# A change to a kernel

A Trainium2 kernel in raw Bass for eight cores. Each change is traced through the code before it is run; then its result is given, and at the end why.

## The inputs

The reference program's inputs, by name, type and shape, before any split over the cores:

~~~text
L0_attn_hidden_states: float32 [8, 512, 128]
L0_attn_Wq: float32 [128, 128]
L0_attn_bq: float32 [128]
L0_attn_Wk: float32 [128, 128]
L0_attn_bk: float32 [128]
L0_attn_Wv: float32 [128, 128]
L0_attn_bv: float32 [128]
L0_attn_Wo: float32 [128, 128]
L0_attn_bo: float32 [128]
L0_attn_dist_emb: float32 [73, 8]
L0_ffn_Win: float32 [128, 64]
L0_ffn_bin_: float32 [64]
L0_ffn_W1: float32 [64, 16]
L0_ffn_b1: float32 [64, 16]
L0_ffn_W2: float32 [64, 16]
L0_ffn_b2: float32 [64]
L0_ffn_Wout: float32 [64, 128]
L0_ffn_bout: float32 [128]
~~~

## The kernel

This version passes the check below.

~~~python
from contextlib import ExitStack
import numpy as np
import concourse.bass as bass
from concourse import mybir
from concourse.bass_utils import run_bass_kernel_spmd
F32 = mybir.dt.float32
F16 = mybir.dt.float16
ALU = mybir.AluOpType
ACT = mybir.ActivationFunctionType
AX_X = mybir.AxisListType.X
NCORES = 8
L, H = 512, 128
NH, D = 16, 8
LEFT, RIGHT = 64, 8
NPOS = LEFT + RIGHT + 1
M, INNER = 64, 16
P = 128
LT = L // P
LN_EPS = 1e-5
SCALE = float(D) ** -0.5
VW = 16
GQ = 16
NPAIR = L // GQ
HG = NH // 2
CH = 64
NCH = L // CH
GC = CH // GQ
BQ = 32
NEXP = NCH * LT
J = 4
NBLK = L // J
CB = CH // J
PARTS = 4
MROW = 3 * 2 * D
RBEG = GQ + RIGHT
RTILE = P
KR, KL = 0, L - RBEG
KW = KL + L
KT0 = RTILE - RBEG
TW = KW - KT0
TL = L - RTILE
YOFF = P + LEFT - J
YL = YOFF + P
YROFF = -J
YR = P + J
YLEN = YL + YR
E_WQ, E_WK, E_ID, E_COL = 0, H, 2 * H, 3 * H
COL_BQ, COL_BK, COL_EL, COL_ER, COL_BIN, COL_B2, COL_BV = range(7)
NCOL = 7
E_M4 = E_COL + NCOL
E_M8 = E_M4 + J
E_TL, E_TR, E_LO, E_NLO = (E_M8 + HG + n for n in range(4))
E_END = E_M8 + HG + 4
L_WV, L_WO, L_WIN, L_WOUT = 0, H, 2 * H, 2 * H + M
L_ROW = L_WOUT + 2 * H
L_W1 = L_ROW + 2 * H
L_B1, L_W2 = L_W1 + INNER, L_W1 + 2 * INNER
L_END = L_W1 + 3 * INNER
Q_BANK, K_BANK = 0, 1
B0 = 3
O_BANK = 7
AHEAD = 7
VSTEP = AHEAD + LT + 1
SUMS, TURN, OUT = range(3)
def events():
    ev = []
    for lt in range(LT):
        done = VSTEP + 2 * LT * lt + LT
        ev += [(done + 1, SUMS, lt), (done + 2, TURN, lt), (done + 3, OUT, lt)]
    return ev
EVENTS = events()
NSTEP = EVENTS[-1][0] + 1
def row_chunk(k):
    if k == NPAIR - 1:
        return NCH - 1
    return k // GC - 1 if k % GC == 0 and GC <= k < NPAIR else None
def ring_banks(k):
    return [0, 1, 2] + ([O_BANK] if k <= VSTEP - 2 else []) + ([B0 + 2, B0 + 3] if k <= AHEAD - 2 else [])
def ring_plan():
    order = [2, 0, O_BANK, 1, B0 + 2, B0 + 3]
    user, plan = {}, {}
    for k in range(NPAIR):
        for who in [("max", 2 * k), ("max", 2 * k + 1)] + ([("row", row_chunk(k))] if row_chunk(k) is not None else []):
            bank = next(b for b in order if b in ring_banks(k))
            plan[who] = bank, user.get(bank)
            user[bank] = who
            order.remove(bank)
            order.append(bank)
    return plan, user
PLAN, _ = ring_plan()
def last_user(banks, before):
    return max(n for (what, n), (bank, _) in PLAN.items() if what == "max" and bank in banks and n < 2 * before)
def in_band(rt, first, n):
    lt = first // P
    if rt == lt:
        return True
    if rt < lt:
        return rt * P + P - 1 > first - LEFT
    return rt * P < first + n - 1 + RIGHT
def build(nc, x, early, late, toep_raw, out):
    q_d = [nc.dram_tensor(f"q_heads_{n}", [2, 4, 2, D, L], F16, kind="Internal").ap() for n in ("hi", "lo")]
    k_d = [nc.dram_tensor(f"keys_{n}", [2, 4, 2 * D, TW], F16, kind="Internal").ap() for n in ("hi", "lo")]
    with ExitStack() as ctx:
        def sb(name, shape, dt=F32):
            return ctx.enter_context(nc.sbuf_tensor(name, shape, dt))
        def pb(name, shape):
            return ctx.enter_context(nc.psum_tensor(name, shape, F32))
        def sem(name):
            return ctx.enter_context(nc.semaphore(name))
        base = sb("base", [P, LT, H])
        ew = sb("ew", [P, E_END])
        lw = sb("lw", [P, L_END])
        traw = sb("traw", [P, YLEN])
        toep = sb("toep", [P, YLEN], F16)
        tlow = sb("tlow", [P, YLEN], F16)
        colc = sb("colc", [P, 5])
        stats = sb("stats", [P, LT, 6])
        mv = sb("mv", [P, LT, 2])
        var = sb("var", [P, LT])
        std = sb("std", [P, LT])
        tmp = sb("tmp", [P, 3, LT])
        rstd = sb("rstd", [P, LT])
        warm = sb("warm", [P, 2])
        xn = sb("xn", [P, LT, H])
        xT = sb("xT", [P, L])
        qnh = sb("qnh", [P, L], F16)
        qnl = sb("qnl", [P, L], F16)
        kh = sb("kh", [P, KW], F16)
        kl = sb("kl", [P, TW], F16)
        bqc = sb("bqc", [P, NH, NBLK], F16)
        bq3 = sb("bq3", [P, NBLK, NH, J], F16)
        m4h = sb("m4h", [P, J], F16)
        qjh = sb("qjh", [P, J, NBLK], F16)
        qjl = sb("qjl", [P, J, NBLK], F16)
        ident16 = sb("ident16", [P, P], F16)
        sel = sb("sel", [P, 2, NH, PARTS, D], F16)
        bd = sb("bd", [P, NPAIR, GQ // J, HG, J], F16)
        kst = sb("kst", [P, 4, TW], F16)
        qbd = sb("qbd", [P, 4, 2, L], F16)
        vrow = sb("vrow", [P, LT, NH, VW])
        prob = sb("prob", [P, 2, LT, P // BQ, NH, BQ])
        osb = sb("osb", [P, L])
        rden = sb("rden", [P, NH])
        onorm = sb("onorm", [P, NH, D])
        oT = sb("oT", [P, P])
        mcol = sb("mcol", [P, NCH, 2, 2, GC // 2], F16)
        mrow = sb("mrow", [GC, 2, 2 * P], F16)
        rows = sb("rows", [P, H])
        s_in = sb("s_in", [P, L // 2])
        relu = sb("relu", [P, INNER, L // 2])
        gT = sb("gT", [P, L // 2])
        ps = pb("ps", [P, 8, L])
        ps_b, ps_o = ps[:, B0:B0 + 4], ps[:, O_BANK]
        ident = ew[:, E_ID:E_ID + P]
        def col(n):
            return ew[:, E_COL + n:E_COL + n + 1]
        d_x, d_early, d_late, d_toep = sem("d_x"), sem("d_early"), sem("d_late"), sem("d_toep")
        d_kst, d_qbd = sem("d_kst"), sem("d_qbd")
        d_q, d_k = ([sem(f"{n}_{x}") for x in ("hi", "lo")] for n in ("d_q", "d_k"))
        c_stats, c_var, c_rstd, c_col, c_xn = sem("c_stats"), sem("c_var"), sem("c_rstd"), sem("c_col"), sem("c_xn")
        t_full, c_xTa, c_xTd = sem("t_full"), sem("c_xTa"), sem("c_xTd")
        q_full, k_full, v_full, s_full, b_sel = sem("q_full"), sem("k_full"), sem("v_full"), sem("s_full"), sem("b_sel")
        c_qn, c_qnl, c_qjl, c_kh, c_kl, c_toep, c_toepl = (sem(n) for n in ("c_qn", "c_qnl", "c_qjl", "c_kh", "c_kl", "c_toep", "c_toepl"))
        c_sel, c_bqc, h_turn, c_id = sem("c_sel"), sem("c_bqc"), sem("h_turn"), sem("c_id")
        c_v, c_s, c_base, c_rows, c_m4 = sem("c_v"), sem("c_s"), sem("c_base"), sem("c_rows"), sem("c_m4")
        c_qj, c_bd, c_qbd0, c_kst0, c_po = sem("c_qj"), sem("c_bd"), sem("c_qbd0"), sem("c_kst0"), sem("c_po")
        c_bq0, c_bqp = sem("c_bq0"), sem("c_bqp")
        a_full, a_free, b_full, e_done = sem("a_full"), sem("a_free"), sem("b_full"), sem("e_done")
        p_done, o_free, s_rec = sem("p_done"), sem("o_free"), sem("s_rec")
        w_full, w_free, o_full, o_ev = sem("w_full"), sem("w_free"), sem("o_full"), sem("o_ev")
        r_full, g_step, d_out = sem("r_full"), sem("g_step"), sem("d_out")
        d_m = [sem("d_m0"), sem("d_m1")]
        NQDMA = 12
        NG = 10
        NBD = 5
        def load_diagonal(eng, a, x):
            for g in range(2):
                for r in range(2):
                    row = 64 * g + 2 * D * a + D * r
                    eng.dma_start(qbd[row:row + D, :, r], q_d[x][g, :, r].rearrange("s d q -> d s q")).then_inc(d_qbd, 16)
        def load_keys(eng, a, x):
            for g in range(2):
                row = 64 * g + 2 * D * a
                eng.dma_start(kst[row:row + 2 * D], k_d[x][g].rearrange("s r k -> r s k")).then_inc(d_kst, 16)
        def spread_head(op, h):
            return op(bd[:, :, :, h].rearrange("p u b j -> p (u b) j"), qnh[:].rearrange("p (b j) -> p b j", j=J), ew[:, E_M8 + h:E_M8 + h + 1], None, ALU.mult)
        with nc.Block() as block:
            @block.sync
            def _(sp):
                sp.dma_start(base[:], x.rearrange("(t p) f -> p t f", p=P)).then_inc(d_x, 16)
                sp.dma_start(traw[:], toep_raw).then_inc(d_toep, 16)
                sp.dma_start(lw[:], late).then_inc(d_late, 16)
                sp.wait_ge(c_qn, 1)
                sp.dma_start(q_d[0].rearrange("g s r d q -> (g s r d) q"), qnh[:]).then_inc(d_q[0], 16)
                sp.wait_ge(c_qnl, 1)
                sp.dma_start(q_d[1].rearrange("g s r d q -> (g s r d) q"), qnl[:]).then_inc(d_q[1], 16)
                sp.wait_ge(d_q[0], 16)
                sp.wait_ge(c_qbd0, 1)
                load_diagonal(sp, 0, 0)
                load_diagonal(sp, 1, 0)
                sp.wait_ge(d_q[1], 16)
                load_diagonal(sp, 2, 1)
                for c in range(NCH):
                    sp.wait_ge(w_free, c + 1)
                    for u in range(2):
                        dst = bass.AP(qbd, MROW * 8 * L + CH * c + 2 * GQ * u, [[64 * 8 * L, 2], [L, HG], [1, 2 * GQ]])
                        src = bass.AP(mrow, (u * 2 + c % 2) * 2 * P, [[2 * 4 * P, 2], [2 * GQ, HG], [1, 2 * GQ]])
                        sp.dma_start(dst, src).then_inc(d_m[c % 2], 16)
                for n in range(LT):
                    sp.wait_ge(o_ev, 3 * n + 3)
                    sp.dma_start(out[n * P:(n + 1) * P], base[:, n]).then_inc(d_out, 16)
                sp.wait_ge(d_out, 16 * LT)
            @block.gpsimd
            def _(pool):
                ones = float(np.array([0x3C003C00], np.uint32).view(np.float32)[0])
                nc.gpsimd.memset(kst[:].rearrange("p s k -> p (s k)").bitcast(F32), ones).then_inc(c_kst0, 1)
                nc.gpsimd.memset(sel[:].rearrange("p x h a d -> p (x h a d)").bitcast(F32), 0.0).then_inc(c_sel, 1)
                nc.gpsimd.memset(qbd[:].rearrange("p s r q -> p (s r q)").bitcast(F32), 0.0).then_inc(c_qbd0, 1)
                pool.wait_ge(d_early, 16)
                nc.gpsimd.tensor_copy(m4h[:], ew[:, E_M4:E_M4 + J]).then_inc(c_m4, 1)
                nc.gpsimd.tensor_copy(ident16[:], ident).then_inc(c_id, 1)
                pool.wait_ge(c_sel, 1)
                for x, a in ((0, 0), (0, 1), (1, 2)):
                    nc.gpsimd.tensor_copy(sel[:, x, :, a], ident.rearrange("p (h d) -> p h d", d=D)).then_inc(c_sel, 1)
                pool.wait_ge(d_late, 16)
                nc.gpsimd.tensor_tensor(rows[:], lw[:, L_ROW:L_ROW + H], lw[:, L_ROW + H:L_ROW + 2 * H], ALU.add).then_inc(c_rows, 1)
                pool.wait_ge(c_m4, 1)
                pool.wait_ge(c_bqc, 4)
                for n in range(1, NCH):
                    for first in (CB * n, CB * n + 8):
                        b = slice(first, first + 8)
                        shape = [P, 8, NH, J]
                        nc.gpsimd.tensor_tensor(bq3[:, b], bqc[:, :, b].rearrange("p h b -> p b h").unsqueeze(3).broadcast_to(shape),
                                                m4h[:].unsqueeze(1).unsqueeze(1).broadcast_to(shape), ALU.mult).then_inc(c_bqp, 1)
                w2 = lw[:, L_W2:L_W2 + INNER].unsqueeze(2).broadcast_to([P, INNER, L // 2])
                n = 0
                for first in (0, INNER // 2):
                    pool.wait_ge(r_full, first + INNER // 2)
                    half = relu[:, first:first + INNER // 2]
                    nc.gpsimd.tensor_tensor(half, half, w2[:, first:first + INNER // 2], ALU.mult).then_inc(g_step, 1)
                    n += 1
                    for m in (4, 2, 1):
                        pool.wait_ge(g_step, n)
                        nc.gpsimd.tensor_tensor(half[:, 0:m], half[:, 0:m], half[:, m:2 * m], ALU.add).then_inc(g_step, 1)
                        n += 1
                    if first == 0:
                        pool.wait_ge(g_step, n)
                        nc.gpsimd.tensor_scalar(relu[:, 0], relu[:, 0], 1.0, col(COL_B2), ALU.mult, ALU.add).then_inc(g_step, 1)
                        n += 1
                pool.wait_ge(g_step, n)
                nc.gpsimd.tensor_tensor(gT[:], relu[:, 0], relu[:, INNER // 2], ALU.add).then_inc(g_step, 1)
                pool.wait_ge(c_xn, LT)
                pool.wait_ge(c_rows, 1)
                nc.gpsimd.tensor_tensor(base[:], base[:], rows[:].unsqueeze(1).broadcast_to([P, LT, H]), ALU.add).then_inc(c_base, 1)
            @block.tensor
            def _(pe):
                def wait_bank(before):
                    if before:
                        what, n = before
                        pe.wait_ge(a_free if what == "max" else w_free, n + 1)
                def max_pair(p):
                    order = []
                    for n, s in enumerate((1, 0)):
                        bank, before = PLAN["max", 2 * p + n]
                        order.append((s, bank))
                        wait_bank(before)
                    if p % GC == 0 and p > 0:
                        pe.wait_ge(c_bqp, 2 * (p // GC))
                    c1 = min(L, GQ * p + RBEG)
                    for k0, k1, off in ((0, c1, KL), (c1, L, KR - RBEG)):
                        if k1 > k0:
                            for s, bank in order[::-1]:
                                rows64 = slice(64 * s, 64 * s + 64)
                                w = bd[rows64, p].rearrange("p b h j -> p (b h j)")
                                nc.tensor.matmul(ps[:, bank, k0:k1], w, kh[rows64, off + k0:off + k1], start=(k0 == 0), stop=True,
                                                 skip_group_check=True, tile_position=(64 * s, 0))
                    for s, bank in order:
                        for b in range(GQ // J):
                            q0 = GQ * p + J * b
                            k0 = max(0, q0 - LEFT)
                            y = k0 - q0 + YOFF
                            m = nc.tensor.matmul(ps[32 * b:32 * b + 32, bank, k0:c1], bq3[:, q0 // J, HG * s:HG * s + HG].rearrange("p h j -> p (h j)"),
                                                 toep[:, y:y + c1 - k0], start=False, stop=True, skip_group_check=True,
                                                 tile_position=(0, 32 * b))
                        m.then_inc(a_full, 1)
                n_turn = [0]
                def exp_unit(i):
                    c, rt = i // LT, i % LT
                    lt = c * CH // P
                    k0 = RTILE * (rt - 1) if rt > lt else TL + P * rt
                    y0 = YL + P * rt + YROFF if rt > lt else P * rt + YOFF
                    if i >= 2:
                        pe.wait_ge(e_done, i - 1)
                    if i == 1:
                        pe.wait_ge(a_free, last_user((B0 + 2, B0 + 3), NPAIR) + 1)
                    if rt == 0:
                        pe.wait_ge(d_m[c % 2], 16 * 2 * (c // 2 + 1))
                    q0, bank = CH * c, 2 * (i % 2)
                    blocks = [q for q in range(q0, q0 + CH, J) if in_band(rt, q, J)]
                    if not blocks:
                        for s in range(4):
                            for g in range(2):
                                rows64 = slice(64 * g, 64 * g + 64)
                                m = nc.tensor.matmul(ps_b[:, bank + g, 2 * CH * s:2 * CH * (s + 1)].rearrange("p (r q) -> p r q", r=2),
                                                     kst[rows64, s, k0:k0 + P], qbd[rows64, s, :, q0:q0 + CH],
                                                     start=(s == 0), stop=True, skip_group_check=True, tile_position=(64 * g, 0))
                    else:
                        banks = [ps_b[:, bank + n].rearrange("p (h q) -> p h q", q=BQ) for n in range(2)]
                        n_turn[0] += 1
                        for turn in range(2):
                            if turn:
                                pe.wait_ge(h_turn, n_turn[0])
                            for s in range(4):
                                for g in range(2):
                                    n = (g + turn) % 2
                                    rows64, h = slice(64 * g, 64 * g + 64), 8 * g + 2 * s
                                    m = nc.tensor.matmul(banks[n][:, h:h + 2], kst[rows64, s, k0:k0 + P], qbd[rows64, s, :, q0 + BQ * n:q0 + BQ * (n + 1)],
                                                         start=(turn == 0 and s == 0), stop=True, skip_group_check=True, tile_position=(64 * g, 0))
                            if not turn:
                                m.then_inc(h_turn, 1)
                            for q in blocks[turn * len(blocks) // 2:(turn + 1) * len(blocks) // 2]:
                                n, at = (q - q0) // BQ, q % BQ
                                m = nc.tensor.matmul(banks[n][:, :, at:at + J], toep[:, y0 - q:y0 - q + P], bq3[:, q // J],
                                                     start=False, stop=True, skip_group_check=True)
                    m.then_inc(b_full, 1)
                def values(lt, rt):
                    if rt == 0:
                        if lt:
                            pe.wait_ge(o_ev, 3 * lt)
                        else:
                            pe.wait_ge(a_free, last_user((O_BANK,), NPAIR) + 1)
                    pe.wait_ge(e_done, LT * (2 * lt + 1) + rt + 1)
                    for h in range(NH):
                        m = nc.tensor.matmul(ps_o[32 * (h % 4):32 * (h % 4) + VW, h // 4 * P:(h // 4 + 1) * P], vrow[:, rt, h],
                                             prob[:, lt % 2, rt, :, h], start=(rt == 0 and h < 4), stop=(rt == LT - 1),
                                             skip_group_check=True, tile_position=(0, 32 * (h % 4)))
                    m.then_inc(p_done, 1)
                def row(c):
                    bank, before = PLAN["row", c]
                    wait_bank(before)
                    pe.wait_ge(a_free, 2 * GC * (c + 1))
                    for n in range(2):
                        m = nc.tensor.matmul(ps[0:GC, bank, n * P:(n + 1) * P], mcol[:, c, n].rearrange("p s u -> p (s u)"), ident16[:],
                                             start=(n == 0), stop=True, skip_group_check=True)
                    m.then_inc(w_full, 1)
                def event(what, i):
                    if what == SUMS:
                        pe.wait_ge(o_free, i + 1)
                        for qd in range(4):
                            m = nc.tensor.transpose(ps_o[:, qd * P:(qd + 1) * P], osb[:, qd * P:(qd + 1) * P], ident)
                    if what == TURN:
                        pe.wait_ge(o_ev, 3 * i + 1)
                        m = nc.tensor.transpose(ps_o[:, 0:P], onorm[:].rearrange("p h d -> p (h d)"), ident)
                    if what == OUT:
                        pe.wait_ge(o_ev, 3 * i + 2)
                        pe.wait_ge(g_step, NG)
                        nc.tensor.matmul(ps_o[:, 0:P], oT[:], lw[:, L_WO:L_WO + H], start=True, stop=False)
                        o = L_WOUT + i // 2 * H
                        m = nc.tensor.matmul(ps_o[:, 0:P], gT[:, i % 2 * P:(i % 2 + 1) * P], lw[:, o:o + H], start=False, stop=True)
                    m.then_inc(o_full, 1)
                pe.wait_ge(d_early, 16)
                for n in range(LT):
                    pe.wait_ge(c_xn, n + 1)
                    nc.tensor.transpose(ps_b[:, n, 0:P], xn[:, n], ident).then_inc(t_full, 1)
                pe.wait_ge(c_xTa, 2)
                pe.wait_ge(c_xTd, 2)
                nc.tensor.matmul(ps[:, Q_BANK], ew[:, E_WQ:E_WQ + H], xT[:], start=True, stop=True).then_inc(q_full, 1)
                nc.tensor.matmul(ps[:, K_BANK], ew[:, E_WK:E_WK + H], xT[:], start=True, stop=True).then_inc(k_full, 1)
                pe.wait_ge(c_sel, 4)
                for x in range(2):
                    if x:
                        pe.wait_ge(c_qjl, 1)
                    else:
                        pe.wait_ge(c_qj, 1)
                    for h in range(NH):
                        for j in range(J):
                            o = h % 4 * NBLK
                            m = nc.tensor.matmul(ps_b[32 * j:32 * j + 32, h // 4, o:o + NBLK],
                                                 sel[:, x, h].rearrange("p a d -> p (a d)"), (qjl if x else qjh)[:, j],
                                                 start=(x == 0 and h % 4 == 0), stop=True, skip_group_check=True, tile_position=(0, 32 * j))
                m.then_inc(b_sel, 1)
                pe.wait_ge(d_late, 16)
                pe.wait_ge(c_po, 2)
                for h in range(2):
                    m = nc.tensor.matmul(ps_o[M * h:M * h + M, 0:L // 2], lw[:, L_WIN:L_WIN + M], xT[:, h * (L // 2):(h + 1) * (L // 2)],
                                         start=True, stop=True)
                m.then_inc(s_full, 1)
                pe.wait_ge(c_bd, 2)
                pe.wait_ge(c_kh, 2)
                pe.wait_ge(c_qjl, 1)
                pe.wait_ge(c_qnl, 1)
                pe.wait_ge(c_toepl, 2)
                pe.wait_ge(c_bq0, 1)
                pe.wait_ge(c_id, 1)
                for k in range(NSTEP):
                    if k == 1:
                        pe.wait_ge(c_bq0, 2)
                        pe.wait_ge(c_s, 1)
                        pe.wait_ge(c_kl, 2)
                    if k == 2:
                        pe.wait_ge(c_bqc, 4)
                    if k < NPAIR:
                        max_pair(k)
                        if row_chunk(k) is not None:
                            row(row_chunk(k))
                    if k == 2:
                        for n in range(LT):
                            m = nc.tensor.matmul(ps_b[:, 0, n * P:(n + 1) * P], xT[:, n * P:(n + 1) * P], lw[:, L_WV:L_WV + H],
                                                 start=(n == 0), stop=True, skip_group_check=True)
                        m.then_inc(v_full, 1)
                    i = k - AHEAD
                    if i == 0:
                        pe.wait_ge(d_kst, 16 * 6)
                        pe.wait_ge(d_qbd, 16 * NQDMA)
                        pe.wait_ge(c_v, 1)
                        pe.wait_ge(c_po, 1)
                    if 0 <= i < NEXP:
                        exp_unit(i)
                    i -= LT + 1
                    if 0 <= i < NEXP and i % (2 * LT) < LT:
                        values(i // (2 * LT), i % (2 * LT))
                    for step, what, i in EVENTS:
                        if step == k:
                            event(what, i)
            @block.vector
            def _(dve):
                def row(c):
                    dve.wait_ge(w_full, c + 1)
                    if c >= 2:
                        dve.wait_ge(d_m[c % 2], 16 * 2 * (c // 2))
                    src = ps[0:GC, PLAN["row", c][0], 0:2 * P]
                    nc.vector.tensor_copy(mrow[:, c % 2].rearrange("m (h x j) -> m x h j", h=HG, j=J),
                                          src.rearrange("m (x h j) -> m x h j", h=HG, j=J)).then_inc(w_free, 1)
                def event(what, i):
                    dve.wait_ge(o_full, 3 * i + 1 + what)
                    if what == SUMS:
                        sums = ps_o.rearrange("p (h i) -> p h i", h=NH)
                        nc.vector.reciprocal(rden[:], sums[:, :, D]).then_inc(s_rec, 1)
                        dve.wait_ge(s_rec, i + 1)
                        nc.vector.tensor_tensor(onorm[:], sums[:, :, 0:D], rden[:].unsqueeze(2).broadcast_to([P, NH, D]), ALU.mult).then_inc(o_ev, 1)
                    if what == TURN:
                        nc.vector.tensor_scalar(oT[:], ps_o[:, 0:P], col(COL_BV), None, ALU.add).then_inc(o_ev, 1)
                    if what == OUT:
                        dve.wait_ge(c_base, 1)
                        nc.vector.tensor_tensor(base[:, i], base[:, i], ps_o[:, 0:P], ALU.add).then_inc(o_ev, 1)
                nc.vector.memset(vrow[:, :, :, D:VW], 1.0).then_inc(c_po, 1)
                nc.vector.memset(ps_o, 0.0).then_inc(c_po, 1)
                dve.wait_ge(d_early, 16)
                for n, e in enumerate((E_TL, E_TR)):
                    nc.vector.tensor_scalar(colc[:, n:n + 1], ew[:, e:e + 1], ew[:, E_NLO:E_NLO + 1], None, ALU.mult).then_inc(c_col, 1)
                nc.vector.scalar_tensor_tensor(out=colc[:, 2:3], in0=col(COL_ER), scalar=col(COL_EL), in1=col(COL_BK),
                                               op0=ALU.subtract, op1=ALU.add).then_inc(c_col, 1)
                dve.wait_ge(d_x, 16)
                for n in range(LT):
                    m = nc.vector.bn_stats(stats[:, n], base[:, n])
                m.then_inc(c_stats, 1)
                dve.wait_ge(c_stats, 1)
                for n in range(LT):
                    m = nc.vector.bn_aggr(mv[:, n], stats[:, n])
                m.then_inc(c_stats, 1)
                dve.wait_ge(c_stats, 2)
                nc.vector.tensor_scalar(var[:], mv[:, :, 1], LN_EPS, None, ALU.add).then_inc(c_var, 1)
                dve.wait_ge(c_var, 2)
                nc.vector.reciprocal(tmp[:, 0], std[:]).then_inc(c_rstd, 1)
                dve.wait_ge(c_rstd, 1)
                nc.vector.scalar_tensor_tensor(out=tmp[:, 1], in0=tmp[:, 0], scalar=-0.5, in1=tmp[:, 0], op0=ALU.mult, op1=ALU.mult).then_inc(c_rstd, 1)
                dve.wait_ge(c_rstd, 2)
                nc.vector.tensor_tensor(tmp[:, 2], tmp[:, 1], var[:], ALU.mult).then_inc(c_rstd, 1)
                dve.wait_ge(c_rstd, 3)
                nc.vector.scalar_tensor_tensor(out=rstd[:], in0=tmp[:, 2], scalar=1.5, in1=tmp[:, 0], op0=ALU.add, op1=ALU.mult).then_inc(c_rstd, 1)
                dve.wait_ge(c_rstd, 4)
                for n in range(LT):
                    nc.vector.tensor_scalar(xn[:, n], base[:, n], mv[:, n, 0:1], rstd[:, n:n + 1], ALU.subtract, ALU.mult).then_inc(c_xn, 1)
                for n in (1, 3):
                    dve.wait_ge(t_full, n + 1)
                    nc.vector.tensor_copy(xT[:, n * P:(n + 1) * P], ps_b[:, n, 0:P]).then_inc(c_xTd, 1)
                dve.wait_ge(c_toep, 2)
                for y0, y1, e in ((0, YL, E_TL), (YL, YLEN, E_TR)):
                    nc.vector.scalar_tensor_tensor(out=toep[:, y0:y1], in0=traw[:, y0:y1], scalar=ew[:, e:e + 1],
                                                   in1=tlow[:, y0:y1], op0=ALU.subtract, op1=ALU.subtract).then_inc(c_toepl, 1)
                dve.wait_ge(c_qn, 1)
                for h in range(NBD):
                    m = spread_head(nc.vector.tensor_scalar, h)
                m.then_inc(c_bd, 1)
                dve.wait_ge(c_qj, 1)
                nc.vector.scalar_tensor_tensor(out=qjl[:], in0=ps[:, Q_BANK].rearrange("p (b j) -> p j b", j=J), scalar=col(COL_BQ), in1=qjh[:],
                                               op0=ALU.add, op1=ALU.subtract).then_inc(c_qjl, 1)
                nc.vector.scalar_tensor_tensor(out=qnl[:], in0=ps[:, Q_BANK], scalar=col(COL_BQ), in1=qnh[:], op0=ALU.add, op1=ALU.subtract).then_inc(c_qnl, 1)
                dve.wait_ge(c_kh, 2)
                nc.vector.scalar_tensor_tensor(out=kl[:, 0:TL], in0=ps[:, K_BANK, RTILE:L], scalar=colc[:, 2:3], in1=kh[:, KT0:KL],
                                               op0=ALU.add, op1=ALU.subtract).then_inc(c_kl, 1)
                dve.wait_ge(b_sel, 1)
                dve.wait_ge(c_m4, 1)
                for u in range(GC):
                    shape = [P, GQ // J, NH, J]
                    b = slice(u * GQ // J, (u + 1) * GQ // J)
                    m = nc.vector.tensor_tensor(bq3[:, b], ps_b.rearrange("p n (h b) -> p b (n h)", h=4)[:, b].unsqueeze(3).broadcast_to(shape),
                                                m4h[:].unsqueeze(1).unsqueeze(1).broadcast_to(shape), ALU.mult)
                    if u == 0:
                        m.then_inc(c_bq0, 1)
                        nc.vector.scalar_tensor_tensor(out=kl[:, TL:TW], in0=ps[:, K_BANK], scalar=col(COL_BK), in1=kh[:, KL:KW],
                                                       op0=ALU.add, op1=ALU.subtract).then_inc(c_kl, 1)
                m.then_inc(c_bq0, 1)
                for k in range(NSTEP):
                    if k < NPAIR:
                        for n, s in enumerate((1, 0)):
                            dve.wait_ge(a_full, 2 * k + n + 1)
                            u = k % GC
                            nc.vector.tensor_reduce(mcol[:, k // GC, u % 2, s, u // 2:u // 2 + 1], ps[:, PLAN["max", 2 * k + n][0]], AX_X, ALU.max,
                                                    negate=True).then_inc(a_free, 1)
                            if row_chunk(k) is not None and n == (k == NPAIR - 1):
                                row(row_chunk(k))
                    for step, what, i in EVENTS:
                        if step == k:
                            event(what, i)
            @block.scalar
            def _(act):
                act.dma_start(ew[:], early).then_inc(d_early, 16)
                act.wait_ge(d_early, 16)
                nc.scalar.activation(warm[:, 0:1], ew[:, E_ID:E_ID + 1], ACT.Sqrt)
                act.wait_ge(c_var, 1)
                nc.scalar.activation(std[:], var[:], ACT.Sqrt).then_inc(c_var, 1)
                nc.scalar.activation(warm[:, 1:2], ew[:, E_ID:E_ID + 1], ACT.Exp)
                act.wait_ge(d_toep, 16)
                act.wait_ge(c_col, 2)
                lo = ew[:, E_LO:E_LO + 1]
                nc.scalar.activation(tlow[:, 0:YL], traw[:, 0:YL], ACT.Identity, bias=colc[:, 0:1], scale=lo).then_inc(c_toep, 1)
                nc.scalar.activation(tlow[:, YL:YLEN], traw[:, YL:YLEN], ACT.Identity, bias=colc[:, 1:2], scale=lo).then_inc(c_toep, 1)
                for n in (0, 2):
                    act.wait_ge(t_full, n + 1)
                    nc.scalar.copy(xT[:, n * P:(n + 1) * P], ps_b[:, n, 0:P]).then_inc(c_xTa, 1)
                act.wait_ge(q_full, 1)
                nc.scalar.activation(qnh[:], ps[:, Q_BANK], ACT.Identity, bias=col(COL_BQ), scale=1.0).then_inc(c_qn, 1)
                nc.scalar.activation(qjh[:], ps[:, Q_BANK].rearrange("p (b j) -> p j b", j=J), ACT.Identity, bias=col(COL_BQ), scale=1.0).then_inc(c_qj, 1)
                act.wait_ge(k_full, 1)
                act.wait_ge(c_col, 3)
                nc.scalar.activation(kh[:, KL:KW], ps[:, K_BANK], ACT.Identity, bias=col(COL_BK), scale=1.0).then_inc(c_kh, 1)
                nc.scalar.activation(kh[:, KR:KL], ps[:, K_BANK, RBEG:L], ACT.Identity, bias=colc[:, 2:3], scale=1.0).then_inc(c_kh, 1)
                act.wait_ge(c_kh, 2)
                act.dma_start(k_d[0].rearrange("g s r k -> (g s r) k"), kh[:, KT0:KW]).then_inc(d_k[0], 16)
                act.wait_ge(c_qn, 1)
                for h in range(NBD, HG):
                    m = nc.scalar.activation(bd[:, :, :, h].rearrange("p u b j -> p (u b) j"), qnh[:].rearrange("p (b j) -> p b j", j=J),
                                             ACT.Copy, scale=ew[:, E_M8 + h:E_M8 + h + 1])
                m.then_inc(c_bd, 1)
                act.wait_ge(s_full, 1)
                nc.scalar.activation(s_in[:], ps_o[:, 0:L // 2], ACT.Identity, bias=col(COL_BIN), scale=1.0).then_inc(c_s, 1)
                act.wait_ge(c_kl, 2)
                act.dma_start(k_d[1].rearrange("g s r k -> (g s r) k"), kl[:]).then_inc(d_k[1], 16)
                act.wait_ge(c_bq0, 2)
                for n in range(4):
                    nc.scalar.copy(bqc[:, 4 * n:4 * n + 4].rearrange("p h b -> p (h b)"), ps_b[:, n]).then_inc(c_bqc, 1)
                act.wait_ge(d_k[0], 16)
                act.wait_ge(c_kst0, 1)
                load_keys(act, 0, 0)
                load_keys(act, 2, 0)
                act.wait_ge(v_full, 1)
                nc.scalar.copy(vrow[:, :, :, 0:D], ps_b[:, 0].rearrange("p (n h d) -> p n h d", n=LT, h=NH)).then_inc(c_v, 1)
                act.wait_ge(d_k[1], 16)
                load_keys(act, 1, 1)
                def mlp_relu(k):
                    nc.scalar.activation(relu[:, k], s_in[:], ACT.Relu, bias=lw[:, L_B1 + k:L_B1 + k + 1],
                                         scale=lw[:, L_W1 + k:L_W1 + k + 1]).then_inc(r_full, 1)
                act.wait_ge(c_s, 1)
                act.wait_ge(d_late, 16)
                for k in range(INNER // 2):
                    mlp_relu(k)
                def take_sums(lt):
                    act.wait_ge(p_done, LT * (lt + 1))
                    if lt:
                        act.wait_ge(o_full, 3 * lt - 2)
                    nc.scalar.copy(osb[:], ps_o).then_inc(o_free, 1)
                for i in range(NEXP):
                    c, rt = i // LT, i % LT
                    lt = c * CH // P
                    act.wait_ge(b_full, i + 1)
                    if lt >= 2:
                        act.wait_ge(p_done, LT * (lt - 2) + rt + 1)
                    q = c % 2 * 2
                    dst = prob[:, lt % 2, rt, q:q + 2]
                    src = ps_b[:, 2 * (i % 2):2 * (i % 2) + 2].rearrange("p n m -> p (n m)")
                    if any(in_band(rt, first, J) for first in range(c * CH, c * CH + CH, J)):
                        dst, src = dst.rearrange("p n h q -> p (n h q)"), src
                    else:
                        dst, src = dst.rearrange("p n h q -> p h n q"), src.rearrange("p (h n q) -> p h n q", n=2, q=BQ)
                    nc.scalar.activation(dst, src, ACT.Exp, scale=SCALE).then_inc(e_done, 1)
                    if i < INNER // 2:
                        mlp_relu(INNER // 2 + i)
                    if i % (2 * LT) == 1 and i > 1:
                        take_sums(i // (2 * LT) - 1)
                take_sums(LT - 1)
def lay_out(a):
    def f(name):
        return np.asarray(a[name])
    emb = f("L0_attn_dist_emb")
    p = np.arange(P)
    part = p // D % PARTS
    low = (part == 1).astype(np.float32)
    early = np.concatenate([
        f("L0_attn_Wq").T, f("L0_attn_Wk").T, np.eye(P, dtype=np.float32),
        f("L0_attn_bq")[:, None], f("L0_attn_bk")[:, None], emb[0][p % D][:, None], emb[NPOS - 1][p % D][:, None],
        f("L0_ffn_bin_")[p % M][:, None], f("L0_ffn_b2")[p % M][:, None],
        f("L0_attn_bv")[:, None], (p[:, None] // 32 == np.arange(J)).astype(np.float32),
        (p[:, None] // D % HG == np.arange(HG)).astype(np.float32),
        np.where(part < 3, emb[0][p % D], 0)[:, None], np.where(part < 3, emb[NPOS - 1][p % D], 0)[:, None],
        low[:, None], -low[:, None]], axis=1)
    wout = np.zeros((P, 2, H), np.float32)
    for h in range(2):
        wout[M * h:M * h + M, h] = f("L0_ffn_Wout")
    rows = [np.broadcast_to(f(n)[None], (P, H)) for n in ("L0_attn_bo", "L0_ffn_bout")]
    inner = [np.concatenate([f(n)] * 2, axis=0) for n in ("L0_ffn_W1", "L0_ffn_b1", "L0_ffn_W2")]
    late = np.concatenate([f("L0_attn_Wv").T, f("L0_attn_Wo").T, f("L0_ffn_Win"), wout.reshape(P, 2 * H), *rows, *inner], axis=1)
    y = np.concatenate([np.arange(YL) - YOFF, np.arange(YR) - YROFF])
    at = np.clip(y[None] - (p // 32)[:, None], -LEFT, RIGHT) + LEFT
    raw = np.where(part[:, None] < 3, emb[at, (p % D)[:, None]], 0).astype(np.float32)
    return {n: np.ascontiguousarray(v) for n, v in (("early", early), ("late", late), ("toep_raw", raw))}
def build_program():
    nc = bass.Bass("TRN2", target_bir_lowering=False)
    shapes = (("x", [L, H]), ("early", [P, E_END]), ("late", [P, L_END]), ("toep_raw", [P, YLEN]))
    ins = [nc.dram_tensor(n, s, F32, kind="ExternalInput").ap() for n, s in shapes]
    build(nc, *ins, nc.dram_tensor("out", [L, H], F32, kind="ExternalOutput").ap())
    return nc
def kernel(**inputs):
    hidden = np.asarray(inputs["L0_attn_hidden_states"])
    weights = lay_out(inputs)
    per_core = [{"x": np.ascontiguousarray(hidden[c]), **weights} for c in range(NCORES)]
    r = run_bass_kernel_spmd(build_program(), per_core, core_ids=list(range(NCORES)))
    return np.stack([r.results[c]["out"] for c in range(NCORES)])
~~~

## The check

Each version is built for the chip and then run in the instruction-level simulator with its race detector on. The run must end, and the outputs must be finite and agree with the reference within bounds. A version can fail by a data race, a semaphore race, a deadlock, NaN or inf, wrong values, a read of memory that it has not written, or a refusal by the build. The simulator fills memory that was never written with NaN and refuses most reads of bytes that still belong to an earlier tile. The race detector takes semaphore waits and drains, with what follows from them, as order. Queue order serves between TensorE's matmuls and transposes, except in the row-tile case below; on another engine it does not order a compute instruction's write after an earlier compute instruction's read, whatever the distance. It also counts as data races, when nothing orders them, two engines on one PSUM bank and 32-partition quadrant, reads included; two matmuls from different row tiles of one tiling mode into one bank and quadrant; and two Pool instructions in which different Q7 cores both read or both write the same 16 partitions, the cores being counted from each operand's start partition. A wait on an engine's compute instruction covers its earlier compute instructions. Most reads of SBUF or PSUM bytes last written under another tensor's name are refused, padding included.

## Change 1, to the kernel above

~~~diff
--- before.py
+++ after.py
@@ -121,6 +121,7 @@
         tmp = sb("tmp", [P, 3, LT])
         rstd = sb("rstd", [P, LT])
         warm = sb("warm", [P, 2])
+        idle = sb("idle", [P, L], F16)
         xn = sb("xn", [P, LT, H])
         xT = sb("xT", [P, L])
         qnh = sb("qnh", [P, L], F16)
@@ -168,6 +169,7 @@
         a_full, a_free, b_full, e_done = sem("a_full"), sem("a_free"), sem("b_full"), sem("e_done")
         p_done, o_free, s_rec = sem("p_done"), sem("o_free"), sem("s_rec")
         w_full, w_free, o_full, o_ev = sem("w_full"), sem("w_free"), sem("o_full"), sem("o_ev")
+        c_idle = sem("c_idle")
         r_full, g_step, d_out = sem("r_full"), sem("g_step"), sem("d_out")
         d_m = [sem("d_m0"), sem("d_m1")]
         NQDMA = 12
@@ -358,6 +360,13 @@
                         o = L_WOUT + i // 2 * H
                         m = nc.tensor.matmul(ps_o[:, 0:P], gT[:, i % 2 * P:(i % 2 + 1) * P], lw[:, o:o + H], start=False, stop=True)
                     m.then_inc(o_full, 1)
+                def keep_busy(n, bank, cols=L):
+                    for _ in range(n):
+                        nc.tensor.matmul(ps[:, bank, 0:cols], idle[:, 0:P], idle[:, 0:cols], start=True, stop=True)
+                pe.wait_ge(c_idle, 1)
+                keep_busy(10, 2)
+                pe.wait_ge(d_x, 16)
+                keep_busy(9, 2)
                 pe.wait_ge(d_early, 16)
                 for n in range(LT):
                     pe.wait_ge(c_xn, n + 1)
@@ -409,6 +418,8 @@
                                                  start=(n == 0), stop=True, skip_group_check=True)
                         m.then_inc(v_full, 1)
                     i = k - AHEAD
+                    if 2 <= k < AHEAD:
+                        keep_busy(2, B0 + 1, L // 2)
                     if i == 0:
                         pe.wait_ge(d_kst, 16 * 6)
                         pe.wait_ge(d_qbd, 16 * NQDMA)
@@ -443,6 +454,7 @@
                     if what == OUT:
                         dve.wait_ge(c_base, 1)
                         nc.vector.tensor_tensor(base[:, i], base[:, i], ps_o[:, 0:P], ALU.add).then_inc(o_ev, 1)
+                nc.vector.memset(idle[:].bitcast(F32), 0.0).then_inc(c_idle, 1)
                 nc.vector.memset(vrow[:, :, :, D:VW], 1.0).then_inc(c_po, 1)
                 nc.vector.memset(ps_o, 0.0).then_inc(c_po, 1)
                 dve.wait_ge(d_early, 16)
~~~

### Trace

1. The hunks, in order.
 - `idle = sb("idle", [P, L], F16)`: a new SBUF tensor, 1024 bytes per partition.
 - `c_idle`: a new semaphore.
 - `keep_busy(n, bank, cols)`: matmuls from `idle` into `ps[:, bank, 0:cols]`, with start and stop set. Ten then nine go to bank 2, before the transposes.
 - In the loop, for k = 2..6, two matmuls go to bank B0 + 1 = 4, columns 0:256.
 - VectorE: a memset of `idle` as F32, incrementing `c_idle`.

2. Operands of the filler. `idle[:, 0:P]` is 128x128 fp16 and `idle[:, 0:cols]` at most 512 columns; the output is 512 fp32, one bank. The memset through `bitcast(F32)` covers 256 words, which is all 512 halves, so every byte is written under the name `idle`. `pe.wait_ge(c_idle, 1)` precedes the first read. `c_idle` has one increment and one waiter, so its wait can be met in one way only.

3. Space. `relu` takes 16 × 256 × 4 = 16384 bytes, `prob` 2·4·4·16·32·4 = 65536, `bd` 32·4·8·4·2 = 8192, `qbd` 8192, `kst` about 4·TW·2 with TW = 488+512−104 = 896, so 7168. `toep`, `tlow` and `traw` have YLEN = 188+128+132 = 448, under 4 KiB together. `vrow` is 4096 and `bq3` 16384. The weights `ew` and `lw` are about 1.6 KiB and 3.3 KiB. The remainder is a few tens of KiB. The sum stays well below 208 KiB, so 1 KiB more fits.

4. Early filler, bank 2. Who else touches bank 2 first? `ring_plan` starts with order [2, 0, 7, 1, 5, 6], so `("max", 0)` gets bank 2 with no earlier user. Its first write is a TensorE matmul with `start=(k0 == 0)`, and queue order serves there. Row tiles: the filler uses the full array, while max_pair uses `tile_position=(64 * s, 0)` with 64 rows. The rule names two row tiles of one tiling mode; these are different modes. Many waits on other engines also stand between: c_xn, c_xTa, c_qj and c_bd. `pe.wait_ge(c_xTa, 2)` follows ScalarE's wait on `t_full`, whose transposes come after all nineteen fillers and whose increments cover the earlier ones. VectorE's first read of bank 2 comes after `a_full`, also later. Closed.

5. Waits before the filler: `c_idle` comes from the first VectorE instruction, which has no wait in front, and `d_x` from the first SP DMA. Neither depends on PE. `pe.wait_ge(d_x, 16)` adds no cycle. `c_po` counts are unchanged, since the new memset increments only `c_idle`.

6. Loop filler, bank 4. Is bank 4 in the ring? `ring_banks` gives 0, 1, 2, 7, 5 and 6; bank 4 is not among them. `ps_b` is banks 3..6, so bank 4 is `ps_b[:, 1]`. The first filler comes at k = 2, after max_pair(2) and the v matmuls, which write bank 3.

7. Earlier users of bank 4: the transpose `ps_b[:, 1, 0:P]` read by VectorE for n = 1; the sel matmuls, heads 4..7; VectorE reads of `ps_b` for bq3, u = 0..3; ScalarE copies of `ps_b[:, n]` into `bqc`, n = 1. Are all finished before k = 2's filler? `pe.wait_ge(c_bq0, 2)` at k = 1 covers the VectorE products, whose second increment is on u = 3. `pe.wait_ge(c_bqc, 4)` at k = 2 covers the ScalarE copies, and stands ahead of both max_pair(2) and the filler. GpSimd reads `bqc` in SBUF, not PSUM.

8. Later users of bank 4. At k = 7, i = 0: `exp_unit(0)` writes banks `ps_b` 0 and 1, that is 3 and 4. With c = 0, rt = 0, blocks exist; for turn 0, s = 0 both g values start with `start=(turn == 0 and s == 0)`. The first matmul in bank 4 is n = 1, columns h = 8 and 9; its start clears the bank × quadrants over all 128 output partitions, since the weights are `k0:k0 + P`. The filler's written bits are therefore cleared, and its finite zeros are overwritten. ScalarE reads bank 4 after `b_full`. In between, no engine reads bank 4: ScalarE's v copy reads `ps_b[:, 0]`, bank 3.

9. Row tile conflict at bank 4: filler with 128 rows against `tile_position=(64 * g, 0)` at k = 7. These are different tiling modes, and between them stand `d_kst`, `d_qbd` and, for c = 0, `d_m[0] >= 32`. The `d_m[0]` chain runs through mrow from `w_full` of `row(0)` at k = 4. That increment follows fillers of k = 2, 3 only; the fillers at k = 4..6 are ordered by the TensorE queue alone. The PSUM page's collision statement covers row tiles of one mode, and the Trainium skill says matmuls start and complete in program order. The same file's passing order also mixes full-array `toep` matmuls with 64-row ones in one bank in `exp_unit`, which shows the detector accepts that mix.

10. Other neighbours. Concurrent access while the filler runs: VectorE reduces ring banks 0, 1, 2, 7, 5 or 6, never 4. `tile_position` is not given to the filler, as with the Q and K projections with full operands. `skip_group_check` is absent: the filler is a closed start-and-stop group, and at k = 2 the sel groups in bank 4 had `stop=True`. `s_full` and later events are unchanged; no counted semaphore gains an increment.

11. Forecast: it should pass. The riskiest new access is the bank 4 write at k = 2, closed by `pe.wait_ge(c_bqc, 4)` together with `pe.wait_ge(c_bq0, 2)`. The zeros left there are overwritten under the starting matmuls of `exp_unit(0)`.

Verdict before the run: it passes the check (chance of passing: 93 in 100).

### Result

The version passed the check. It also gave the right result on a Trainium2 chip.

## Why change 1 passed

A near version failed with a data race:

~~~text
PsumBankConflict: PSUM bank conflict (core 0): PE WRITE(ps) and the earlier DVE READ(ps) both use PSUM bank 4, partitions 0-31, and nothing orders them: the earlier instruction is DVE instruction #40 and engine PE is only synchronized with DVE instructions through #36.
Prior Instruction I-1819 : DVE TensorTensor out=[dt.float16@bq3_set+768:[[8192, 128], [1, 256]]] in=[dt.float32@ps_set+1548:[[4096, 128], [1, 4], [128, 16], [0, 4]], dt.float16@m4h_set:[[4, 128], [0, 4], [0, 16], [1, 4]]] op=AluOpType.mult  update:S[c_bq0]++1
[cut]
~~~

From that version to this one:

~~~diff
--- before.py
+++ after.py
@@ -419,7 +419,5 @@
                         m.then_inc(v_full, 1)
                     i = k - AHEAD
-                    if k < AHEAD:
-                        if k == 3:
-                            pe.wait_ge(c_bqc, 4)
+                    if 2 <= k < AHEAD:
                         keep_busy(2, B0 + 1, L // 2)
                     if i == 0:
~~~

The riskiest new write is the filler in bank 4, which is `ps_b[:, 1]`. The VectorE products that build `bq3` and the ScalarE copies into `bqc` both read that bank earlier. The guard `if 2 <= k < AHEAD:` places the first such filler after `pe.wait_ge(c_bq0, 2)` (k = 1) and `pe.wait_ge(c_bqc, 4)` (k = 2), so both sets of reads are finished.

The near version used `if k < AHEAD:`, so it also filled at k = 0. There PE had waited only for `c_bq0` at 1, the u = 0 product. The message fits: the prior read writes `bq3_set+768`, the u = 3 product, which carries the second `c_bq0` increment, and PE is synchronized "only" through #36. Its own wait at k == 3 came too late. The same fillers at k = 0 and 1 also had no wait on the `bqc` copies; no run reports that pair.

The deciding rule is the check's, and the PSUM page agrees: two engines may not use one bank and quadrant unordered.

Later, `exp_unit(0)` starts with `start=(turn == 0 and s == 0)` in bank 4, clearing the bits the filler set, so its zeros are overwritten.

The trace in hindsight. Step 7 decided it, naming both waits that cover the earlier readers of bank 4.

Step 9 is false in "the fillers at k=4..6 are ordered by the TensorE queue alone". In `ring_plan`, pair 7 takes banks 1 and 2; bank 2's last user is max 11, so `wait_bank` waits for `a_free` at 12. That follows `a_full` 12 from `max_pair(5)`, issued after the k = 4 fillers. Only those of k = 5 and 6 rest on the queue.

Step 3 puts `lw` at "about 3.3 KiB"; 880 × 4 = 3520 bytes is about 3.4.

Step 9 also leaned on the passing code's mix of full-array and 64-row matmuls; the pass settles that doubt for the checker, and the reported chip run gave the right result.

To carry over. When filler matmuls are added to a PSUM bank that other engines read or write earlier, find the last such access on each engine and check that semaphore waits or drains, with what follows from them, order TensorE after it before the first filler trip, not merely a later one.
